# A change to a kernel

A Trainium2 kernel in raw Bass. Each change is traced through the code before it is run; then its result is given, and at the end why.

## The inputs

From the reference program:

~~~python
kernel_name = 'mk_adj_resnorm_d2_adj_r2_974245'
_drawn_inputs = setup_inputs
def setup_inputs(seed: int=0):
    np.random.seed(seed)
    _w = jnp.asarray
    def _rec_inputs():
        import jax
        import jax.numpy as jnp
        _gk = jax.random.key(seed)
        x = -0.0005207 + 1.001 * jax.random.normal(jax.random.fold_in(_gk, 1), (8192, 128), jnp.float32)
        _a = jax.random.bernoulli(jax.random.fold_in(_gk, 2), 0.000244141, (8192, 8192))
        _a = jnp.logical_or(_a, jnp.eye(8192, dtype=bool))
        _af = _a.astype(jnp.float32)
        _af = _af * jax.random.uniform(jax.random.fold_in(_gk, 3), (8192, 8192), jnp.float32, 0.05, 1)
        adj = _af
        return (x, adj)
    x, adj = _rec_inputs()
    def _L0_gnn_setup():
        import jax, jax.numpy as jnp
        import numpy as np
        ALPHA = 0.1
        N, F = (8192, 128)
        key = jax.random.key(seed)
        k1, k2, k3 = jax.random.split(key, 3)
        x = jax.random.normal(k1, (N, F), dtype=jnp.float32)
        adj = jax.random.uniform(k2, (N, N), dtype=jnp.float32)
        h = jax.random.normal(k3, (N, F), dtype=jnp.float32)
        return {'x': x, 'adj': adj, 'h': h}
    _L0_gnn_all = _L0_gnn_setup()
    _L0_gnn_in = {k: v for k, v in _L0_gnn_all.items() if k in ('h',)}
    del _L0_gnn_all
    def _L1_gnn_setup():
        import jax, jax.numpy as jnp
        import numpy as np
        N = 6144
        F_IN = 128
        F_OUT = 128
        key = jax.random.key(seed)
        k1, k2, k3, k4, k5, k6, k7 = jax.random.split(key, 7)
        stdv = 1.0 / np.sqrt(F_OUT)
        return {'feats': jax.random.normal(k1, (N, F_IN), dtype=jnp.float32), 'node_adj': jax.random.normal(k2, (N, N), dtype=jnp.float32), 'edge_adj': jax.random.normal(k3, (N, N), dtype=jnp.float32), 'node_weight': jax.random.uniform(k4, (2 * F_IN, F_OUT), dtype=jnp.float32, minval=-stdv, maxval=stdv), 'node_bias': jax.random.uniform(k5, (F_OUT,), dtype=jnp.float32, minval=-stdv, maxval=stdv), 'edge_weight': jax.random.uniform(k6, (F_IN, F_OUT), dtype=jnp.float32, minval=-stdv, maxval=stdv), 'edge_bias': jax.random.uniform(k7, (F_OUT,), dtype=jnp.float32, minval=-stdv, maxval=stdv)}
    _L1_gnn_all = _L1_gnn_setup()
    _L1_gnn_in = {k: v for k, v in _L1_gnn_all.items() if k in ('node_weight', 'node_bias', 'edge_weight', 'edge_bias')}
    del _L1_gnn_all
    return {'x': x, 'adj': adj, 'L0_gnn_h': _L0_gnn_in['h'], 'L1_gnn_node_weight': _L1_gnn_in['node_weight'], 'L1_gnn_node_bias': _L1_gnn_in['node_bias'], 'L1_gnn_edge_weight': _L1_gnn_in['edge_weight'], 'L1_gnn_edge_bias': _L1_gnn_in['edge_bias']}
def setup_inputs(seed=0):
    import zlib
    import numpy as np
    out = dict(_drawn_inputs(seed))
    spreads = {}
    factors = {}
    for name, (base, spread) in spreads.items():
        noise = np.random.default_rng([zlib.crc32(name.encode()), seed]).standard_normal(out[name].shape)
        drawn = base * np.exp(spread * noise) if base else spread * noise
        out[name] = jnp.asarray(drawn.astype(out[name].dtype))
    for name, factor in factors.items():
        out[name] = (out[name] * factor).astype(out[name].dtype)
    return out
~~~

## The kernel

This version passes the check below. Parts that the changes do not touch are left out, as marked.

~~~python
import concourse.bass as bass
from concourse import mybir
from contextlib import ExitStack
def two_layer_graph_kernel(nc, x, adj, h, wn, bn, we, be, out, x1_rows):
    fp32, bf16, fp16 = mybir.dt.float32, mybir.dt.bfloat16, mybir.dt.float16
    i32, u32 = mybir.dt.int32, mybir.dt.uint32
    ALU = mybir.AluOpType
    ACT = mybir.ActivationFunctionType
    AX = mybir.AxisListType
    P = 128
    N, F = x.shape
    ALPHA, EPS = 0.1, 1e-5
    TILES = N // P
    RING = 4
    LAST = TILES // RING
    SEG = 64
    SEGS = N // SEG
    K1 = 16
    K2 = 8
    BLOCKS = 3
    ITEMS = BLOCKS * P
    GATHERS = [BLOCKS, BLOCKS - 1] * (RING // 2)
    EDGES = (BLOCKS - 1) * P + P // 2
    PARTS = 4
    PW = N // PARTS
    LIFT = 2.0 ** 20
    LARGE = 3.0e38
    SEG_ROW, SEG_NO = range(2)
    FIELDS = 6
    COLUMN, ROW, VALUE = range(3)
    CW = 512
    CB = CW // P
    SLOTS = 4
    TURNS = N // CW // SLOTS
# ... lines 35 to 42 left out
    with ctx:
        def sb(name, shape, dt=fp32):
            return ctx.enter_context(nc.sbuf_tensor(name, shape, dt))
        def pair(name, shape, dt=fp32):
            return [sb(f"{name}{i}", shape, dt) for i in range(2)]
        def ring(name, shape, dt=fp32):
            return [sb(f"{name}{s}", shape, dt) for s in range(RING)]
        def sem(name):
            return ctx.enter_context(nc.semaphore(name))
        ident = sb("ident", [P, P])
        ones = sb("ones", [P, P])
        before = sb("before", [P, P])
        place_no = sb("place_no", [P, K1 + ITEMS], fp16)
        row_no = sb("row_no", [P, P])
# ... lines 57 to 62 left out
        A = pair("adj", [P, N])
# ... lines 64 to 84 left out
        val = pair("val", [P, BLOCKS, K2])
        col = pair("col", [P, BLOCKS, K2], u32)
        held2 = pair("held2_", [P, BLOCKS, K2])
        not_own = pair("not_own", [P, BLOCKS, K2])
        held3 = pair("held3_", [P, BLOCKS, K2])
        left = pair("left", [P, BLOCKS, K2])
        entry2 = pair("entry2_", [P, BLOCKS, K2, FIELDS], bf16)
        place2 = pair("place2_", [P, BLOCKS, K2 + ITEMS], bf16)
        rec2 = pair("rec2_", [P, BLOCKS, FIELDS])
        edge = pair("edge", [P, BLOCKS, 3])
        edge_col = ring("edge_col", [P, BLOCKS], u32)
        edges = sb("edges", [P, TILES, BLOCKS, 3])
        columns = sb("columns", [P, TILES, BLOCKS], u32)
        diag_val = sb("diag_val", [P, TILES, 1])
        diag_pos = sb("diag_pos", [P, TILES, 1])
        deg = sb("deg", [P, TILES, 1])
        cnt = sb("cnt", [P, TILES, BLOCKS])
        largest = sb("largest", [P, TILES, 1])
        ends1 = sb("ends1", [P, TILES, 1])
        ends2 = sb("ends2", [P, TILES, BLOCKS])
        least = sb("least", [P, TILES, 1])
        G = ring("gathered", [P, BLOCKS, F])
        pick = pair("pick", [P, BLOCKS + 1, 2, P])
        X1 = sb("X1", [P, TILES, F])
        X1_turns = X1[:, :, :].rearrange("p (u s) f -> p u s f", s=RING)
# ... lines 110 to 112 left out
        node = pair("node", [P, F])
        stats = pair("stats", [P, 6])
# ... lines 115 to 122 left out
        bank = [ctx.enter_context(nc.psum_tensor(f"bank{i}", [P, 512], fp32)) for i in range(8)]
# ... lines 124 to 129 left out
        proj2 = bank[4:6]
# ... lines 131 to 157 left out
            ("edge_col2_ready", "x1_tile_ready", "pick2_ready", "sums2_ready", "sumsT2_ready", "proj2_ready", "node_ready",
             "var2_ready", "std2_ready", "result_ready", "norm2_step", "scale2_step")]
        columns_ready = sem("columns_ready")
# ... lines 161 to 165 left out
        def need(eng, s, value):
            if not isinstance(value, int) or value > 0:
                eng.wait_ge(s, value)
        def hold(eng, s, value):
            if not isinstance(value, int) or value > 0:
                eng.wait_ge(s, value)
                eng.sem_inc(wait_carrier, 1)
        def of(turn, j, lag):
            t = turn * RING + (j - lag)
            if isinstance(t, int) and not 0 <= t < TILES:
                return None
            return t, (j - lag) % RING, turn + (j - lag) // RING
        def steps(eng, step, lag):
            for j in range(2 * RING):
                step(j // RING, j % RING)
            with eng.Fori(2, LAST) as turn:
                for j in range(RING):
                    step(turn, j)
            for j in range(lag):
                step(LAST + j // RING, j % RING)
# ... lines 186 to 199 left out
                 "node_ready", "var_ready", "std_ready", "tile_done", "step"]
        S = {l: {n: sem(f"general_{n}_{l}") for n in names} for l in (1, 2)}
# ... lines 202 to 204 left out
        def _(sp):
            def loads(turn, j):
                if now := of(turn, j, 0):
                    t, s, _ = now
                    i = s % 2
                    for q in range(PARTS):
                        hold(sp, converted, t * PARTS + (q + 1 - 2 * PARTS))
                        sp.dma_start(A[i][:, q * PW:(q + 1) * PW], adj_tiles[:, t, q * PW:(q + 1) * PW])\
                            .then_inc(adj_landed[i][q], 16)
                if now := of(turn, j, 3):
                    t, s, _ = now
                    hold(sp, var_ready, t - (RING - 1))
                    sp.dma_start(xt[s][:, :], x_blocks[:, t, :]).then_inc(rows_landed[s], 16)
                    sp.dma_start(ht[s][:, :], h_blocks[:, t, :]).then_inc(rows_landed[s], 16)
            steps(sp, loads, 3)
            sp.dma_start(Wn, wn.rearrange("(a p) f -> p a f", p=P)).then_inc(weights_landed, 16)
            sp.dma_start(We, we).then_inc(weights_landed, 16)
            sp.dma_start(bn_row, bn.rearrange("(a f) -> a f", a=1)).then_inc(weights_landed, 16)
            sp.dma_start(be_row, be.rearrange("(a f) -> a f", a=1)).then_inc(weights_landed, 16)
            with sp.Fori(0, LAST) as u:
                hold(sp, x1_ready, u * RING + RING)
                sp.dma_start(x1_turns[:, u, :, :], X1_turns[:, u, :, :]).then_inc(x1_landed, 16)
            with sp.Fori(0, TILES) as t:
                hold(sp, result_ready, t + 1)
                sp.dma_start(out_blocks[:, t, :], X1[:, t, :]).then_inc(out_landed, 16)
            sp.wait_ge(out_landed, 16 * TILES)
            sp.wait_ge(verdict_ready, 1)
            general = sp.value_load(verdict[0:1, 0:1], min_val=0, max_val=1)
            with sp.If(general > 0):
                sp.dma_start(gX, x_blocks).then_inc(g_blocks_landed, 16)
                sp.dma_start(gH, h_blocks).then_inc(g_blocks_landed, 16)
                for l in (1, 2):
                    if l == 2:
                        sp.wait_ge(S[1]["chunk_transposed"], CHUNK0 + TILES * TURNS * SLOTS)
                    sp.sem_inc(S[l]["chunk_transposed"], CHUNK0)
                    with sp.Fori(0, TILES) as t:
                        with sp.Fori(0, TURNS) as u:
                            for s in range(SLOTS):
                                sp.wait_ge(S[l]["chunk_transposed"], (t * TURNS + u) * SLOTS + (s + 1))
                                sp.dma_start(chunk[s], adj_chunks[:, t, u, s, :]).then_inc(chunk_landed[l][s], 16)
                        if l == 2:
                            sp.wait_ge(S[2]["tile_done"], t + 1)
                            sp.dma_start(out_blocks[:, t, :], gH[:, t, :]).then_inc(g_out_landed, 16)
                sp.wait_ge(g_out_landed, 16 * TILES)
        @block.gpsimd
        def _(pool):
# ... lines 251 to 275 left out
            def apart(t, s, own):
                i = s % 2
                for q in range(PARTS):
                    hold(pool, adj_landed[i][q], own * 32 + (s // 2 * 16 + 16))
                hold(pool, diag_ready, t - 1)
                own_block = A[i][:, :].rearrange("p (b c) -> p b c", c=P)[:, t, :]
                gp.tensor_tensor(diag[i][:, :], own_block, ident[:, :], ALU.mult).then_inc(diag_step, 1)
                hold(pool, diag_step, t + 1)
                gp.tensor_tensor(own_block, own_block, diag[i][:, :], ALU.subtract).then_inc(diag_apart, 1)
            def segment_entries(t, i):
                hold(pool, top_ready, t + 1)
                hold(pool, packed1_ready, t - 1)
                gp.tensor_tensor(entry1[i][:, :, SEG_ROW], my_row[:, :], held[i][:, :], ALU.mult)
                gp.tensor_copy(entry1[i][:, :, SEG_NO], top[i][:, :]).then_inc(entry1_ready, 1)
            def segment_gather(t, i, s):
                hold(pool, rec1_ready, t + 1)
# ... lines 292 to 300 left out
                gp.tensor_tensor(own_col[i][:, :], own_col[i][:, :], rec1[i][:, :, SEG_ROW], ALU.add)
                gp.tensor_tensor(base[:, :], base[:, :], base_step[:, :], ALU.add).then_inc(base_step_done, 1)
                hold(pool, index_step, 3 * t + 2)
                gp.tensor_scalar(seg_index[i][:, :], seg_at[i][:, :], 0.0, None, ALU.max).then_inc(index_step, 1)
                hold(pool, index_step, 3 * t + 3)
                for b in range(BLOCKS):
                    gp.indirect_dma_start(
                        out=segs[i][:, b, :], out_offset=None, in_=adj_segments,
                        in_offset=bass.IndirectOffsetOnAxis(ap=seg_index[i][:, b:b + 1], axis=0),
                        bounds_check=N * SEGS - 1, oob_is_err=False).then_inc(segs_gathered[s], 16)
            def edge_gather(t, i, s):
                hold(pool, rec2_ready, t + 1)
                q, e = rec2[i], edge[i]
                gp.tensor_scalar(e[:, :, COLUMN], q[:, :, 1], float(SEG), float(-SEG), ALU.mult, ALU.add)
                gp.tensor_tensor(e[:, :, VALUE], q[:, :, 3], q[:, :, 4], ALU.add).then_inc(edge_step, 1)
                gp.tensor_copy(e[:, :, ROW], q[:, :, 0])
                hold(pool, edge_step, 2 * t + 1)
                gp.tensor_tensor(e[:, :, COLUMN], e[:, :, COLUMN], q[:, :, 2], ALU.add)
                gp.tensor_tensor(e[:, :, VALUE], e[:, :, VALUE], q[:, :, 5], ALU.add).then_inc(edge_step, 1)
                hold(pool, acc_ready, t - (RING - 1))
                hold(pool, edge_step, 2 * t + 2)
                gp.tensor_copy(edges[:, t, :, :], e[:, :, :])
                gp.tensor_scalar(edge_col[s][:, :], e[:, :, COLUMN], 0.0, None, ALU.max).then_inc(edge_ready, 1)
                hold(pool, edge_ready, t + 1)
                for b in range(BLOCKS):
                    gp.indirect_dma_start(
                        out=G[s][:, b, :], out_offset=None, in_=x,
                        in_offset=bass.IndirectOffsetOnAxis(ap=edge_col[s][:, b:b + 1], axis=0),
                        bounds_check=N - 1, oob_is_err=False).then_inc(gathered[s], 16)
            def layer1(turn, j):
                if now := of(turn, j, -1):
                    apart(*now)
                if now := of(turn, j, 1):
                    segment_gather(now[0], now[1] % 2, now[1])
                if now := of(turn, j, 3):
                    edge_gather(now[0], now[1] % 2, now[1])
                if now := of(turn, j, 0):
                    segment_entries(now[0], now[1] % 2)
# ... lines 339 to 341 left out
            with pool.Fori(2, LAST - 1) as turn:
                for j in range(RING):
                    layer1(turn, j)
            for j in range(RING + 3):
                layer1(LAST - 1 + j // RING, j % RING)
            pool.wait_ge(edge_ready, TILES)
            column = edges[:, :, :, COLUMN]
            gp.tensor_scalar(column, column, 0.0, None, ALU.max).then_inc(columns_ready, 1)
            pool.wait_ge(columns_ready, 1)
            last_block = edges[:, :, BLOCKS - 1, COLUMN].rearrange("p (u i) -> p u i", i=2)
            gp.tensor_tensor(last_block[:, :, 0], last_block[:, :, 0], last_block[:, :, 1], ALU.add)\
                .then_inc(columns_ready, 1)
            pool.wait_ge(columns_ready, 2)
            gp.tensor_copy(columns[:, :, :], column).then_inc(columns_ready, 1)
            pool.wait_ge(columns_ready, 3)
            def next_columns(t, s):
                hold(pool, sums2_ready, t - (RING - 1))
                gp.tensor_copy(edge_col[s][:, :], columns[:, t, :]).then_inc(edge_col2_ready, 1)
            def layer2(turn, j):
                if now := of(turn, j, -1):
                    next_columns(*now[:2])
                t, s, _ = of(turn, j, 0)
                hold(pool, sums2_ready, t - (RING - 1) + (s + 1) % 2)
                hold(pool, edge_col2_ready, t + 1)
                for b in range(GATHERS[s]):
                    gp.indirect_dma_start(
                        out=G[s][:, b, :], out_offset=None, in_=x1_rows,
                        in_offset=bass.IndirectOffsetOnAxis(ap=edge_col[s][:, b:b + 1], axis=0),
                        bounds_check=N - 1, oob_is_err=False).then_inc(gathered2[s], 16)
            pool.wait_ge(acc_ready, TILES)
            next_columns(0, 0)
            pool.wait_ge(x1_landed, 16 * LAST)
            for j in range(2 * RING):
                layer2(j // RING, j % RING)
            with pool.Fori(2, LAST - 1) as turn:
                for j in range(RING):
                    layer2(turn, j)
            for j in range(RING):
                layer2(LAST - 1, j)
        @block.tensor
        def _(pe):
            pe.wait_ge(const_ready, 17)
            def segments_before(t, s):
                i = s % 2
                need(pe, top_ready, t + 1)
                nc.tensor.matmul(counts[i][:, 0:1], before[:, :], deg[:, t, :], start=True, stop=True)\
                    .then_inc(counts1_ready, 1)
            def edges_before(t, s):
                i = s % 2
                need(pe, edges_found, t + 1)
                nc.tensor.matmul(edge_counts[i], before[:, :], cnt[:, t, :], start=True, stop=False)
                for b in range(1, BLOCKS):
                    last = nc.tensor.matmul(edge_counts[i][:, b:BLOCKS], ones[:, :], cnt[:, t, 0:BLOCKS - b],
                                            start=False, stop=(b == BLOCKS - 1))
                last.then_inc(counts2_ready, 1)
            def segment_list(t, s):
                i = s % 2
                need(pe, place1_ready, t + 1)
                need(pe, entry1_ready, t + 1)
                need(pe, rec1_ready, t - 1)
                for b in range(BLOCKS):
                    for k in range(K1):
                        at = K1 - k + b * P
                        last = nc.tensor.matmul(packed1[i][:, 2 * b:2 * b + 2], place1[i][:, at:at + P],
                                                entry1[i][:, k, :], start=(k == 0), stop=(k == K1 - 1))
                last.then_inc(packed1_ready, 1)
            def edge_list(t, s):
                i = s % 2
# ... lines 410 to 412 left out
                for to in range(BLOCKS):
                    for b in range(BLOCKS):
                        for k in range(K2):
                            at = K2 - k + to * P - (P // 2 if to == BLOCKS - 1 and i == 1 else 0)
                            last = nc.tensor.matmul(packed2[i][:, FIELDS * to:FIELDS * (to + 1)],
                                                    place2[i][:, b, at:at + P], entry2[i][:, b, k, :],
                                                    start=(b == 0 and k == 0),
                                                    stop=(b == BLOCKS - 1 and k == K2 - 1))
                last.then_inc(packed2_ready, 1)
            def row_sums(t, s, own):
                i = s % 2
                need(pe, gathered[s], own * (16 * BLOCKS) + 16 * BLOCKS)
                need(pe, pick_ready, t + 1)
                need(pe, diag_pick_ready, t + 1)
                need(pe, rows_landed[s], own * 32 + 32)
                need(pe, var_ready, t - 1)
                for b in range(BLOCKS):
                    nc.tensor.matmul(acc1[i][:, 0:F], pick[i][:, b, 1, :], G[s][:, b, :],
                                     start=(b == 0), stop=False)
                nc.tensor.matmul(acc1[i][:, 0:F], pick[i][:, BLOCKS, 1, :], xt[s][:, :], start=False, stop=True)\
                    .then_inc(acc_ready, 1)
            def layer1(turn, j):
                if now := of(turn, j, 4):
                    row_sums(*now)
                if now := of(turn, j, 0):
                    segments_before(*now[:2])
                if now := of(turn, j, 2):
                    edges_before(*now[:2])
                if now := of(turn, j, 0):
                    segment_list(*now[:2])
                if now := of(turn, j, 2):
                    edge_list(*now[:2])
            steps(pe, layer1, 4)
            pe.wait_ge(weights_landed, 64)
            def layer2(turn, j):
                if now := of(turn, j, 0):
                    t, s, own = now
                    i = s % 2
                    need(pe, gathered2[s], own * (16 * GATHERS[s]) + 16 * GATHERS[s])
                    need(pe, x1_tile_ready, t + 1)
                    need(pe, pick2_ready, t + 1)
                    need(pe, sumsT2_ready, t - 1)
                    for b in range(BLOCKS):
                        rows = G[s - i] if b == BLOCKS - 1 else G[s]
                        nc.tensor.matmul(sums2[i][:, 0:2 * P], rows[:, b, :], pick[i][:, b, :, :],
                                         start=(b == 0), stop=False)
                    nc.tensor.matmul(sums2[i][:, 0:2 * P], x1_tile[i], pick[i][:, BLOCKS, :, :],
                                     start=False, stop=True).then_inc(sums2_ready, 1)
                if now := of(turn, j, 1):
                    t, s, _ = now
                    i = s % 2
                    need(pe, sumsT2_ready, t + 1)
                    need(pe, var2_ready, t - 1)
                    node, edge_out = proj2[i][:, 0:F], proj2[i][:, F:2 * F]
                    nc.tensor.matmul(node, sumsT2[i][:, 0, :], Wn[:, 0, :], start=True, stop=False)
                    nc.tensor.matmul(node, ones[0:1, :], bn_row, start=False, stop=True)
                    nc.tensor.matmul(edge_out, sumsT2[i][:, 1, :], We, start=True, stop=False)
                    nc.tensor.matmul(edge_out, ident[:, :], X1[:, t, :], start=False, stop=False)
                    nc.tensor.matmul(edge_out, ones[0:1, :], be_row, start=False, stop=True)\
                        .then_inc(proj2_ready, 1)
            steps(pe, layer2, 1)
            pe.wait_ge(bad_ready, 1)
            nc.tensor.matmul(judged[:, 0:1], ones[:, :], bad_any[:, :], start=True, stop=True).then_inc(judged_ready, 1)
            pe.wait_ge(verdict_ready, 1)
            general = pe.value_load(verdict[0:1, 0:1], min_val=0, max_val=1)
            with pe.If(general > 0):
                pe.wait_ge(g_blocks_landed, 32)
                pe.wait_ge(zero_ready, 1)
                for l in (1, 2):
                    q = S[l]
                    rows = gX if l == 1 else gX1
                    if l == 2:
                        pe.wait_ge(S[1]["tile_done"], TILES)
                    def transposes(n, s, u_turn):
                        pe.wait_ge(chunk_landed[l][s], 16 * u_turn + 16)
                        pe.wait_ge(q["adjT_ready"], n + (ADJT0 - 1))
                        for b in range(CB):
                            last = nc.tensor.transpose(tp[s % 2][:, b * P:(b + 1) * P],
                                                       chunk[s][:, b * P:(b + 1) * P], ident[:, :])
                        last.then_inc(q["chunk_transposed"], 1)
                    def products(n, s, u):
                        pe.wait_ge(q["adjT_ready"], n + (ADJT0 + 1))
                        if l == 2:
                            pe.wait_ge(q["masks_ready"], n + 1)
                        parts = [adjT] if l == 1 else [adjT, posT, negT]
                        for b in range(CB):
                            for a, part in enumerate(parts):
                                last = nc.tensor.matmul(acc[a][:, 0:F], part[s % 2][:, b * P:(b + 1) * P],
                                                        rows[:, u * (SLOTS * CB) + (s * CB + b), :],
                                                        start=False, stop=False, skip_group_check=True)
                        last.then_inc(q["adjT_used"], 1)
                    with pe.Fori(0, TILES) as t:
                        pe.wait_ge(q["acc_free"], t + 1)
# ... lines 506 to 516 left out
                        for a in range(1 if l == 1 else 3):
                            last = nc.tensor.matmul(acc[a][:, 0:F], zero, ident[:, :], start=False, stop=True,
                                             skip_group_check=True)
                        last.then_inc(q["acc_ready"], 1)
                        if l == 2:
                            pe.wait_ge(q["sums_ready"], t + 1)
                            for a in range(3):
                                last = nc.tensor.transpose(tail[:, a * P:(a + 1) * P], sums[:, a, :], ident[:, :])
                            last.then_inc(q["sumsT_made"], 1)
                            pe.wait_ge(q["sumsT_ready"], t + 1)
                            nc.tensor.matmul(proj[:, 0:F], sumsT[:, 1, :], Wn[:, 0, :], start=True, stop=False)
# ... lines 528 to 533 left out
        def _(act):
            act.wait_ge(const_ready, 17)
            def first_magnitudes(t, s, own):
                i = s % 2
                need(act, diag_apart, t + 1)
                need(act, diag_ready, t)
                nc.scalar.activation(discard[:, :], diag[i][:, :], ACT.Copy,
                                     accum_out=diag_val[:, t, :]).then_inc(diag_ready, 1)
                need(act, folded, t - 1)
                magnitudes(t, i, 0)
            def magnitudes(t, i, q):
                nc.scalar.activation(mag[i][:, q * PW:(q + 1) * PW], A[i][:, q * PW:(q + 1) * PW], ACT.Abs,
                                     scale=LIFT).then_inc(converted, 1)
            def diagonal_pick(t, s):
                i = s % 2
                need(act, acc_ready, t - 1)
                nc.scalar.activation(pick[i][:, BLOCKS, 1, :], ident[:, :], ACT.Copy, scale=diag_val[:, t, :])\
                    .then_inc(diag_pick_ready, 1)
            def segment_records(t, s):
                i = s % 2
                need(act, packed1_ready, t + 1)
                need(act, entry2_ready, t - 1)
                nc.scalar.activation(rec1[i][:, :, :], packed1[i][:, 0:2 * BLOCKS].rearrange("p (b c) -> p b c", c=2),
                                     ACT.Copy).then_inc(rec1_ready, 1)
            def edge_records(t, s):
                i = s % 2
                need(act, packed2_ready, t + 1)
                need(act, edge_ready, t - 1)
                packed = packed2[i][:, 0:FIELDS * BLOCKS].rearrange("p (b c) -> p b c", c=FIELDS)
                nc.scalar.activation(rec2[i][:, 0:BLOCKS - 1, :], packed[:, 0:BLOCKS - 1, :], ACT.Copy)
                nc.scalar.activation(rec2[i][:, BLOCKS - 1, :], packed[:, BLOCKS - 1, :], ACT.Copy,
                                     scale=half[:, i:i + 1]).then_inc(rec2_ready, 1)
            def deviation(t, s):
                i = s % 2
                need(act, var_ready, t + 1)
                nc.scalar.activation(std[i][:, :], mv[i][:, 1:2], ACT.Sqrt, bias=eps[:, :]).then_inc(std_ready, 1)
# ... lines 570 to 591 left out
            for j in range(RING + 4):
                layer1(LAST - 1 + j // RING, j % RING)
            def layer2(turn, j):
                if now := of(turn, j, 0):
                    t, s, _ = now
                    i = s % 2
                    need(act, sums2_ready, t - 1)
                    nc.scalar.activation(x1_tile[i], X1[:, t, :], ACT.Copy)
                    for kind, scale in enumerate((diag_pos, diag_val)):
                        last = nc.scalar.activation(pick[i][:, BLOCKS, kind, :], ident[:, :], ACT.Copy,
                                                    scale=scale[:, t, :])
                    last.then_inc(x1_tile_ready, 1)
                if now := of(turn, j, 1):
                    t, s, _ = now
                    i = s % 2
                    need(act, sums2_ready, t + 1)
                    nc.scalar.activation(sumsT2[i], sums2[i][:, 0:2 * P].rearrange("p (a i) -> p a i", a=2),
                                         ACT.Copy).then_inc(sumsT2_ready, 1)
                if now := of(turn, j, 2):
                    t, s, _ = now
                    i = s % 2
                    need(act, proj2_ready, t + 1)
                    need(act, var2_ready, t - 1)
                    nc.scalar.activation(node[i][:, :], proj2[i][:, 0:F], ACT.Relu).then_inc(node_ready, 1)
                if now := of(turn, j, 3):
                    t, s, _ = now
                    i = s % 2
                    need(act, var2_ready, t + 1)
                    nc.scalar.activation(std[i][:, :], mv[i][:, 1:2], ACT.Sqrt, bias=eps[:, :]).then_inc(std2_ready, 1)
            act.wait_ge(x1_ready, TILES)
            act.wait_ge(diag_pos_ready, 1)
            steps(act, layer2, 3)
            act.wait_ge(verdict_ready, 1)
            general = act.value_load(verdict[0:1, 0:1], min_val=0, max_val=1)
            with act.If(general > 0):
                for l in (1, 2):
                    q = S[l]
                    act.sem_inc(q["adjT_ready"], ADJT0)
                    act.sem_inc(q["adjT_used"], USED0)
                    with act.Fori(0, TILES) as t:
                        with act.Fori(0, TURNS) as u:
                            for s in range(SLOTS):
                                n = (t * TURNS + u) * SLOTS + s
                                act.wait_ge(q["chunk_transposed"], n + (CHUNK0 + 1))
# ... lines 636 to 638 left out
                        if l == 2:
                            act.wait_ge(q["proj_ready"], t + 1)
                            nc.scalar.activation(g_node[:, :], proj[:, 0:F], ACT.Relu).then_inc(q["node_ready"], 1)
                        act.wait_ge(q["var_ready"], t + 1)
                        nc.scalar.activation(g_std[:, :], g_mv[:, 1:2], ACT.Sqrt, bias=eps[:, :]).then_inc(q["std_ready"], 1)
        @block.vector
        def _(dve):
            ve = nc.vector
            dve.wait_ge(const_ready, 17)
            FOLDS = 4
# ... lines 649 to 661 left out
            def filled_segments(t, s):
                i = s % 2
                need(dve, folded, t + 1)
                ve.scalar_tensor_tensor(filled[:, :], seg_max[i][:, :], 0.0, seg_no[:, :], ALU.is_gt, ALU.mult)\
                    .then_inc(scan_step, 1)
            def last_8(t, s):
                i = s % 2
                hold(dve, entry1_ready, t - 1)
                hold(dve, scan_step, 4 * t + 1)
                ve.max(top[i][:, 0:8], filled[:, :]).then_inc(scan_step, 1)
            def without_8(t, s):
                i = s % 2
                hold(dve, scan_step, 4 * t + 2)
                ve.match_replace(rest[:, :], top[i][:, 0:8], filled[:, :], 0.0).then_inc(scan_step, 1)
            def next_8(t, s):
                i = s % 2
                hold(dve, scan_step, 4 * t + 3)
                ve.max(top[i][:, 8:16], rest[:, :]).then_inc(scan_step, 1)
            def how_many(t, s):
                i = s % 2
                need(dve, scan_step, 4 * t + 4)
                ve.tensor_scalar(held[i][:, :], top[i][:, :], 0.0, 0.0, ALU.is_gt, ALU.add,
                                 accum_out=deg[:, t, :]).then_inc(top_ready, 1)
            def largest_8(t, s, own):
                i = s % 2
                hold(dve, segs_gathered[s], own * (16 * BLOCKS) + 16 * BLOCKS)
                for b in range(BLOCKS):
                    last = ve.max(val[i][:, b, :], segs[i][:, b, :])
                last.then_inc(found_step, 1)
                ve.tensor_reduce(least[:, t, :], segs[i][:, :, :], AX.XY, ALU.min)
            def where(t, s):
                i = s % 2
                hold(dve, found_step, 4 * t + 1)
                for b in range(BLOCKS):
                    last = ve.max_index(col[i][:, b, :], val[i][:, b, :], segs[i][:, b, :])
                last.then_inc(found_step, 1)
                ve.scalar_tensor_tensor(held2[i][:, :, :], val[i][:, :, :], 0.0,
                                        in_use[i][:, :].unsqueeze(2).to_broadcast([P, BLOCKS, K2]),
                                        ALU.is_gt, ALU.mult).then_inc(found_step, 1)
            def other_than_diagonal(t, s):
                i = s % 2
                need(dve, found_step, 4 * t + 2)
                ve.tensor_tensor(not_own[i][:, :, :], col[i][:, :, :],
                                 own_col[i][:, :].unsqueeze(2).to_broadcast([P, BLOCKS, K2]),
                                 ALU.not_equal).then_inc(found_step, 1)
                ve.tensor_reduce(largest[:, t, :], val[i][:, :, :], AX.XY, ALU.max)
                need(dve, found_step, 4 * t + 3)
                ve.tensor_reduce(cnt[:, t, :], held2[i][:, :, :], AX.X, ALU.add)
            def entries_held(t, s):
                i = s % 2
                need(dve, found_step, 4 * t + 4)
                ve.tensor_tensor(held3[i][:, :, :], held2[i][:, :, :], not_own[i][:, :, :], ALU.mult)\
                    .then_inc(edges_found, 1)
            def segment_places(t, s):
                i = s % 2
                need(dve, counts1_ready, t + 1)
                ve.tensor_tensor(ends1[:, t, :], counts[i][:, 0:1], deg[:, t, :], ALU.add)
                need(dve, packed1_ready, t - 1)
                ve.tensor_scalar(place1[i][:, :], place_no[:, :], counts[i][:, 0:1], None, ALU.is_equal)\
                    .then_inc(place1_ready, 1)
            def edge_entries(t, s):
                i = s % 2
                e = entry2[i]
                need(dve, edges_found, t + 1)
                ve.tensor_tensor(left[i][:, :, :], val[i][:, :, :], held3[i][:, :, :], ALU.mult).then_inc(entry2_step, 1)
                need(dve, packed2_ready, t - 1)
                for field in (SEG_ROW, SEG_NO):
                    ve.tensor_tensor(e[:, :, :, field], rec1[i][:, :, field:field + 1].to_broadcast([P, BLOCKS, K2]),
                                     held3[i][:, :, :], ALU.mult)
                ve.tensor_tensor(e[:, :, :, 2], col[i][:, :, :], held3[i][:, :, :], ALU.mult)
            def value_part(t, s, part):
                i = s % 2
                need(dve, entry2_step, 5 * t + (2 * part - 5))
                ve.tensor_copy(entry2[i][:, :, :, part], left[i][:, :, :]).then_inc(entry2_step if part < 5 else entry2_ready, 1)
            def value_left(t, s, part):
                i = s % 2
                need(dve, entry2_step, 5 * t + (2 * part - 4))
                ve.tensor_tensor(left[i][:, :, :], left[i][:, :, :], entry2[i][:, :, :, part], ALU.subtract)\
                    .then_inc(entry2_step, 1)
            def edge_places(t, s):
                i = s % 2
                need(dve, counts2_ready, t + 1)
                ve.tensor_tensor(ends2[:, t, :], edge_counts[i], cnt[:, t, :], ALU.add)
                need(dve, packed2_ready, t - 1)
                for b in range(BLOCKS):
                    last = ve.tensor_scalar(place2[i][:, b, :], place_no[:, K1 - K2:K1 + ITEMS],
                                            edge_counts[i][:, b:b + 1], None, ALU.is_equal)
                last.then_inc(place2_ready, 1)
            def value_picks(t, s):
                i = s % 2
                need(dve, edge_ready, t + 1)
                need(dve, acc_ready, t - 1)
                for b in range(BLOCKS):
                    last = ve.tensor_scalar(pick[i][:, b, 1, :], row_no[:, :], edges[:, t, b, ROW:ROW + 1],
                                            edges[:, t, b, VALUE:VALUE + 1], ALU.is_equal, ALU.mult)
                last.then_inc(pick_ready, 1)
            def moments(t, s):
                i = s % 2
                need(dve, acc_ready, t + 1)
                ve.scalar_tensor_tensor(r[i][:, :], acc1[i][:, 0:F], 1.0 - ALPHA, xt[s][:, :],
                                        ALU.mult, ALU.add).then_inc(norm_step, 1)
                need(dve, norm_step, 3 * t + 1)
                ve.scalar_tensor_tensor(r[i][:, :], ht[s][:, :], ALPHA, r[i][:, :],
                                        ALU.mult, ALU.add).then_inc(norm_step, 1)
                need(dve, norm_step, 3 * t + 2)
                ve.bn_stats(stats[i][:, :], r[i][:, :]).then_inc(norm_step, 1)
                hold(dve, norm_step, 3 * t + 3)
                ve.bn_aggr(mv[i][:, :], stats[i][:, :]).then_inc(var_ready, 1)
            def scaled(t, s):
                i = s % 2
                need(dve, std_ready, t + 1)
                ve.reciprocal(rstd[i][:, :], std[i][:, :]).then_inc(scale_step, 1)
                need(dve, scale_step, t + 1)
                ve.tensor_scalar(X1[:, t, :], r[i][:, :], mv[i][:, 0:1], rstd[i][:, :],
                                 ALU.subtract, ALU.mult).then_inc(x1_ready, 1)
            def layer1(turn, j):
                new = of(turn, j, 0)
# ... lines 779 to 809 left out
                    segment_places(*new[:2])
                if old:
                    value_part(*old[:2], 4)
                if now := of(turn, j, 3):
                    value_picks(*now[:2])
                if old:
                    value_left(*old[:2], 4)
                    edge_places(*old[:2])
                    value_part(*old[:2], 5)
            steps(dve, layer1, 5)
            dve.wait_ge(diag_ready, TILES)
            ve.tensor_scalar(diag_pos[:, :, 0], diag_val[:, :, 0], 0.0, None, ALU.is_gt).then_inc(diag_pos_ready, 1)
            def both_picks(t, s):
                i = s % 2
                need(dve, sums2_ready, t - 1)
                for b in range(BLOCKS):
                    ve.tensor_scalar(pick[i][:, b, 0, :], row_no[:, :], edges[:, t, b, ROW:ROW + 1], None, ALU.is_equal)
                    last = ve.tensor_scalar(pick[i][:, b, 1, :], row_no[:, :], edges[:, t, b, ROW:ROW + 1],
                                            edges[:, t, b, VALUE:VALUE + 1], ALU.is_equal, ALU.mult)
                last.then_inc(pick2_ready, 1)
            def moments2(t, s):
                i = s % 2
                need(dve, node_ready, t + 1)
                ve.tensor_tensor(r[i][:, :], node[i][:, :], proj2[i][:, F:2 * F], ALU.add).then_inc(norm2_step, 1)
                need(dve, norm2_step, 2 * t + 1)
                ve.bn_stats(stats[i][:, :], r[i][:, :]).then_inc(norm2_step, 1)
                hold(dve, norm2_step, 2 * t + 2)
                ve.bn_aggr(mv[i][:, :], stats[i][:, :]).then_inc(var2_ready, 1)
            def scaled2(t, s):
                i = s % 2
                need(dve, std2_ready, t + 1)
                ve.reciprocal(rstd[i][:, :], std[i][:, :]).then_inc(scale2_step, 1)
                need(dve, scale2_step, t + 1)
                ve.tensor_scalar(X1[:, t, :], r[i][:, :], mv[i][:, 0:1], rstd[i][:, :],
                                 ALU.subtract, ALU.mult).then_inc(result_ready, 1)
            def layer2(turn, j):
                if now := of(turn, j, 0):
                    both_picks(*now[:2])
                if now := of(turn, j, 4):
                    scaled2(*now[:2])
                if now := of(turn, j, 3):
                    moments2(*now[:2])
            steps(dve, layer2, 4)
            dve.wait_ge(edges_found, TILES)
            everywhere = ALU.max
            ve.tensor_reduce(bad[:, 0:1], deg[:, :, 0], AX.X, everywhere)
            ve.tensor_reduce(bad[:, 1:2], largest[:, :, 0], AX.X, everywhere)
            ve.tensor_reduce(bad[:, 2:3], cnt[:, :, :], AX.XY, everywhere)
            ve.tensor_reduce(bad[:, 3:4], ends1[:, :, 0], AX.X, everywhere)
            ve.tensor_reduce(bad[:, 4:5], ends2[:, :, :], AX.XY, everywhere)
            ve.tensor_reduce(bad[:, 5:6], least[:, :, 0], AX.X, ALU.min)
            ve.tensor_reduce(bad[:, 6:7], diag_val[:, :, 0], AX.X, ALU.min).then_inc(verdict_step, 1)
            dve.wait_ge(verdict_step, 1)
            ve.tensor_scalar(bad[:, 0:1], bad[:, 0:1], float(K1), None, ALU.is_ge)
# ... lines 864 to 866 left out
            ve.tensor_scalar(bad[:, 4:5], bad[:, 4:5], float(EDGES), None, ALU.is_gt)
            ve.tensor_scalar(bad[:, 5:7], bad[:, 5:7], 0.0, None, ALU.is_lt).then_inc(verdict_step, 1)
            dve.wait_ge(verdict_step, 2)
            ve.tensor_reduce(bad_any[:, :], bad[:, 0:7], AX.X, ALU.add).then_inc(bad_ready, 1)
            dve.wait_ge(judged_ready, 1)
            ve.tensor_scalar(verdict[:, :], judged[0:1, 0:1], 0.0, None, ALU.is_gt).then_inc(verdict_ready, 1)
            dve.wait_ge(verdict_ready, 1)
            general = dve.value_load(verdict[0:1, 0:1], min_val=0, max_val=1)
            with dve.If(general > 0):
                dve.wait_ge(g_blocks_landed, 32)
                nc.vector.memset(zero, 0.0).then_inc(zero_ready, 1)
                for l in (1, 2):
                    q = S[l]
                    dve.sem_inc(q["acc_free"], FREE0)
                    STEPS = 4
                    with dve.Fori(0, TILES) as t:
                        done = [0]
                        def step(ins):
                            done[0] += 1
                            ins.then_inc(q["step"], 1)
                            dve.wait_ge(q["step"], t * STEPS + done[0])
                        if l == 2:
                            with dve.Fori(0, TURNS) as u:
                                for s in range(SLOTS):
# ... lines 891 to 894 left out
                                    nc.vector.tensor_scalar(negT[s % 2], adjT[s % 2], 0.0, None, ALU.is_lt)\
                                        .then_inc(q["masks_ready"], 1)
                        dve.wait_ge(q["acc_ready"], t + 1)
                        if l == 1:
                            step(nc.vector.scalar_tensor_tensor(g_r[:, :], acc[0][:, 0:F], 1.0 - ALPHA, gX[:, t, :],
# ... lines 900 to 902 left out
                        else:
                            for a in range(3):
                                last = nc.vector.tensor_copy(sums[:, a, :], acc[a][:, 0:F])
                            last.then_inc(q["sums_ready"], 1)
                            dve.wait_ge(q["sumsT_made"], t + 1)
                            nc.vector.tensor_copy(sumsT, tail[:, 0:3 * P].rearrange("p (a i) -> p a i", a=3))\
                                .then_inc(q["sumsT_ready"], 1)
                            dve.wait_ge(q["node_ready"], t + 1)
                            step(nc.vector.tensor_tensor(g_r[:, :], g_node[:, :], proj[:, F:2 * F], ALU.add))
                            step(nc.vector.tensor_tensor(g_r[:, :], g_r[:, :], gX1[:, t, :], ALU.add))
# ... lines 913 to 922 left out
_INS = ["x", "adj", "L0_gnn_h", "L1_gnn_node_weight", "L1_gnn_node_bias", "L1_gnn_edge_weight", "L1_gnn_edge_bias"]
def kernel(**inputs):
# ... lines 925 to 930 left out
    for name in _INS:
        a = _np.ascontiguousarray(inputs[name])
        arrays[f"in_{name}"] = a
        args.append(nc.dram_tensor(f"in_{name}", a.shape, _mybir.dt.from_np(a.dtype), kind="ExternalInput").ap())
    shape = inputs["x"].shape
    args.append(nc.dram_tensor("out_0", shape, _mybir.dt.float32, kind="ExternalOutput").ap())
    args.append(nc.dram_tensor("x1_rows", shape, _mybir.dt.float32, kind="Internal").ap())
# ... lines 938 to 941 left out
~~~

## The check

Each version is built for the chip and then run in the instruction-level simulator with its race detector on. The run must end, and the outputs must be finite and agree with the reference within bounds. A version can fail by a data race, a semaphore race, a deadlock, NaN or inf, wrong values, a read of memory that it has not written, or a refusal by the build. The simulator fills memory that was never written with NaN and refuses most reads of bytes that still belong to an earlier tile.

## Change 1, to the kernel above

~~~diff
--- before.py
+++ after.py
@@ -94,7 +94,6 @@
         edge = pair("edge", [P, BLOCKS, 3])
         edge_col = ring("edge_col", [P, BLOCKS], u32)
         edges = sb("edges", [P, TILES, BLOCKS, 3])
-        columns = sb("columns", [P, TILES, BLOCKS], u32)
         diag_val = sb("diag_val", [P, TILES, 1])
         diag_pos = sb("diag_pos", [P, TILES, 1])
         deg = sb("deg", [P, TILES, 1])
@@ -351,15 +350,7 @@
             last_block = edges[:, :, BLOCKS - 1, COLUMN].rearrange("p (u i) -> p u i", i=2)
             gp.tensor_tensor(last_block[:, :, 0], last_block[:, :, 0], last_block[:, :, 1], ALU.add)\
                 .then_inc(columns_ready, 1)
-            pool.wait_ge(columns_ready, 2)
-            gp.tensor_copy(columns[:, :, :], column).then_inc(columns_ready, 1)
-            pool.wait_ge(columns_ready, 3)
-            def next_columns(t, s):
-                hold(pool, sums2_ready, t - (RING - 1))
-                gp.tensor_copy(edge_col[s][:, :], columns[:, t, :]).then_inc(edge_col2_ready, 1)
             def layer2(turn, j):
-                if now := of(turn, j, -1):
-                    next_columns(*now[:2])
                 t, s, _ = of(turn, j, 0)
                 hold(pool, sums2_ready, t - (RING - 1) + (s + 1) % 2)
                 hold(pool, edge_col2_ready, t + 1)
@@ -368,16 +359,8 @@
                         out=G[s][:, b, :], out_offset=None, in_=x1_rows,
                         in_offset=bass.IndirectOffsetOnAxis(ap=edge_col[s][:, b:b + 1], axis=0),
                         bounds_check=N - 1, oob_is_err=False).then_inc(gathered2[s], 16)
-            pool.wait_ge(acc_ready, TILES)
-            next_columns(0, 0)
             pool.wait_ge(x1_landed, 16 * LAST)
-            for j in range(2 * RING):
-                layer2(j // RING, j % RING)
-            with pool.Fori(2, LAST - 1) as turn:
-                for j in range(RING):
-                    layer2(turn, j)
-            for j in range(RING):
-                layer2(LAST - 1, j)
+            steps(pool, layer2, 0)
         @block.tensor
         def _(pe):
             pe.wait_ge(const_ready, 17)
@@ -467,7 +450,6 @@
                     nc.tensor.matmul(node, sumsT2[i][:, 0, :], Wn[:, 0, :], start=True, stop=False)
                     nc.tensor.matmul(node, ones[0:1, :], bn_row, start=False, stop=True)
                     nc.tensor.matmul(edge_out, sumsT2[i][:, 1, :], We, start=True, stop=False)
-                    nc.tensor.matmul(edge_out, ident[:, :], X1[:, t, :], start=False, stop=False)
                     nc.tensor.matmul(edge_out, ones[0:1, :], be_row, start=False, stop=True)\
                         .then_inc(proj2_ready, 1)
             steps(pe, layer2, 1)
@@ -601,6 +583,8 @@
                         last = nc.scalar.activation(pick[i][:, BLOCKS, kind, :], ident[:, :], ACT.Copy,
                                                     scale=scale[:, t, :])
                     last.then_inc(x1_tile_ready, 1)
+                if now := of(turn, j, -2):
+                    edge_columns(*now[:2])
                 if now := of(turn, j, 1):
                     t, s, _ = now
                     i = s % 2
@@ -618,9 +602,22 @@
                     i = s % 2
                     need(act, var2_ready, t + 1)
                     nc.scalar.activation(std[i][:, :], mv[i][:, 1:2], ACT.Sqrt, bias=eps[:, :]).then_inc(std2_ready, 1)
+            def edge_columns(t, s):
+                need(act, sums2_ready, t - (RING - 1))
+                nc.scalar.activation(edge_col[s][:, :], edges[:, t, :, COLUMN], ACT.Copy).then_inc(edge_col2_ready, 1)
+            act.wait_ge(columns_ready, 2)
+            act.wait_ge(acc_ready, TILES)
+            edge_columns(0, 0)
+            edge_columns(1, 1)
             act.wait_ge(x1_ready, TILES)
             act.wait_ge(diag_pos_ready, 1)
-            steps(act, layer2, 3)
+            for j in range(2 * RING):
+                layer2(j // RING, j % RING)
+            with act.Fori(2, LAST - 1) as turn:
+                for j in range(RING):
+                    layer2(turn, j)
+            for j in range(RING + 3):
+                layer2(LAST - 1 + j // RING, j % RING)
             act.wait_ge(verdict_ready, 1)
             general = act.value_load(verdict[0:1, 0:1], min_val=0, max_val=1)
             with act.If(general > 0):
@@ -819,36 +816,65 @@
             steps(dve, layer1, 5)
             dve.wait_ge(diag_ready, TILES)
             ve.tensor_scalar(diag_pos[:, :, 0], diag_val[:, :, 0], 0.0, None, ALU.is_gt).then_inc(diag_pos_ready, 1)
-            def both_picks(t, s):
+            def picks(t, s, blocks, kind):
                 i = s % 2
                 need(dve, sums2_ready, t - 1)
-                for b in range(BLOCKS):
-                    ve.tensor_scalar(pick[i][:, b, 0, :], row_no[:, :], edges[:, t, b, ROW:ROW + 1], None, ALU.is_equal)
-                    last = ve.tensor_scalar(pick[i][:, b, 1, :], row_no[:, :], edges[:, t, b, ROW:ROW + 1],
-                                            edges[:, t, b, VALUE:VALUE + 1], ALU.is_equal, ALU.mult)
-                last.then_inc(pick2_ready, 1)
+                for b in blocks:
+                    row = edges[:, t, b, ROW:ROW + 1]
+                    if kind == 0:
+                        last = ve.tensor_scalar(pick[i][:, b, 0, :], row_no[:, :], row, None, ALU.is_equal)
+                    else:
+                        last = ve.tensor_scalar(pick[i][:, b, 1, :], row_no[:, :], row,
+                                                edges[:, t, b, VALUE:VALUE + 1], ALU.is_equal, ALU.mult)
+                if kind == 1 and BLOCKS - 1 in blocks:
+                    last.then_inc(pick2_ready, 1)
+            def with_x1(t, s):
+                i = s % 2
+                need(dve, node_ready, t + 1)
+                ve.tensor_tensor(r[i][:, :], X1[:, t, :], proj2[i][:, F:2 * F], ALU.add).then_inc(norm2_step, 1)
+            def with_node(t, s):
+                i = s % 2
+                need(dve, norm2_step, 3 * t + 1)
+                ve.tensor_tensor(r[i][:, :], r[i][:, :], node[i][:, :], ALU.add).then_inc(norm2_step, 1)
+            def statistics(t, s):
+                i = s % 2
+                need(dve, norm2_step, 3 * t + 2)
+                ve.bn_stats(stats[i][:, :], r[i][:, :]).then_inc(norm2_step, 1)
             def moments2(t, s):
                 i = s % 2
-                need(dve, node_ready, t + 1)
-                ve.tensor_tensor(r[i][:, :], node[i][:, :], proj2[i][:, F:2 * F], ALU.add).then_inc(norm2_step, 1)
-                need(dve, norm2_step, 2 * t + 1)
-                ve.bn_stats(stats[i][:, :], r[i][:, :]).then_inc(norm2_step, 1)
-                hold(dve, norm2_step, 2 * t + 2)
+                hold(dve, norm2_step, 3 * t + 3)
                 ve.bn_aggr(mv[i][:, :], stats[i][:, :]).then_inc(var2_ready, 1)
-            def scaled2(t, s):
+            def inverse_deviation(t, s):
                 i = s % 2
                 need(dve, std2_ready, t + 1)
                 ve.reciprocal(rstd[i][:, :], std[i][:, :]).then_inc(scale2_step, 1)
+            def scaled2(t, s):
+                i = s % 2
                 need(dve, scale2_step, t + 1)
                 ve.tensor_scalar(X1[:, t, :], r[i][:, :], mv[i][:, 0:1], rstd[i][:, :],
                                  ALU.subtract, ALU.mult).then_inc(result_ready, 1)
             def layer2(turn, j):
-                if now := of(turn, j, 0):
-                    both_picks(*now[:2])
-                if now := of(turn, j, 4):
-                    scaled2(*now[:2])
-                if now := of(turn, j, 3):
-                    moments2(*now[:2])
+                new = of(turn, j, 0)
+                old = of(turn, j, 3)
+                older = of(turn, j, 4)
+                if older:
+                    inverse_deviation(*older[:2])
+                if old:
+                    with_x1(*old[:2])
+                if new:
+                    picks(*new[:2], range(0, 1), 0)
+                if older:
+                    scaled2(*older[:2])
+                if old:
+                    with_node(*old[:2])
+                if new:
+                    picks(*new[:2], range(1, BLOCKS), 0)
+                if old:
+                    statistics(*old[:2])
+                if new:
+                    picks(*new[:2], range(0, BLOCKS), 1)
+                if old:
+                    moments2(*old[:2])
             steps(dve, layer2, 4)
             dve.wait_ge(edges_found, TILES)
             everywhere = ALU.max
~~~

### Trace

1. The diff, hunk by hunk.
- Declarations: SBUF `columns` [P, TILES, BLOCKS] u32 goes.
- Pool: the copy into `columns`, `next_columns`, and the waits `columns_ready` 2 and 3 and `acc_ready` go. The layer 2 loop becomes `steps(pool, layer2, 0)`.
- PE: the `ident` × `X1[:, t, :]` matmul into `edge_out` (banks 4, 5) goes.
- ACT: `edge_columns` writes `edge_col[s]` at lag -2, with a prologue for tiles 0 and 1 and new loop bounds. It touches `columns_ready`, `acc_ready`, `sums2_ready` and `edge_col2_ready`.
- DVE: `both_picks`, `moments2` and `scaled2` are split and interleaved. `norm2_step` goes from 2 to 3 per tile. `with_x1` reads `X1` and `proj2`.

2. `columns` removed. Its printed uses were the copy and `next_columns`, both gone. `column` is still defined and used for the clamp, and `last_block` is separate. SBUF only shrinks. Some declarations are left out and are not guessed at.

3. Pool loop counts: N=8192, TILES=64, LAST=16. `steps(pool, layer2, 0)` runs tiles 0 to 7, then `Fori(2, 16)` gives 8 to 63, then a tail of zero. That is each tile once. `of(turn, j, 0)` is never None there, so the tuple unpacking holds.

4. Does dropping `pool.wait_ge(acc_ready, TILES)` let layer 2 gathers overwrite `G` while layer 1 matmuls read it? `pool.wait_ge(x1_landed, 16 * LAST)` stays. SP issues turn u only after `x1_ready` ≥ 4u+4, and `scaled` follows `moments`, which waits `acc_ready` t+1. All 64 `row_sums` are therefore complete. Closed by the `x1_landed` wait.

5. ACT prologue. `act.wait_ge(columns_ready, 2)`: the clamp raises it to 1, Pool waits for 1, and the addition on `last_block` raises it to 2. Both writers of COLUMN are complete, and only Pool increments, so value 2 has one meaning. `act.wait_ge(acc_ready, TILES)`: layer 1 gathers read `edge_col`, and PE waits `gathered[s]` before `acc_ready`, so overwriting `edge_col[0]` and `[1]` is ordered after those reads. Can these waits block anything layer 1 still needs from ACT? They follow the ACT layer 1 loop, and Pool needs only `edge_ready` 64 to reach the increments. No cycle.

6. ACT loop counts. Prologue: columns 0 and 1. Unrolled steps 0 to 7 give columns 2 to 9. `Fori(2, 15)` covers steps 8 to 59 and gives columns 10 to 61; the last is 14*4+3+2=61. The tail has j=0 to 6: steps 60 and 61 give 62 and 63, and step 62 asks for tile 64, for which `of` returns None. Each column is written once and `edge_col2_ready` ends at 64. Lags 1, 2 and 3 reach tile 63 at steps 64, 65 and 66, which j=4, 5, 6 cover. Slot numbers: `(j + 2) % 4` at step 10 (turn 2, j 2) gives slot 0 for tile 12, which is right.

7. Is `edge_col[s]` overwritten while the previous gather reads it? For t=12, ACT waits `sums2_ready` ≥ 9, which is tile 8, the previous user of slot 0. PE's tile 8 waited `gathered2[0]` for 2*48+48=144, all three gathers. For t=13 the wait is 10, so tile 9 is complete, whose `gathered2[1]` wait is 2*32+32=96, both gathers. For t ≤ 3 the value is ≤ 0 and the slot is untouched in layer 2. Pool reads only after `edge_col2_ready` ≥ t+1, and increments come from ACT alone, in tile order through its FIFO.

8. Operand legality and values. Input is fp32 [P, 3] with stride 3 in SBUF, output u32 [P, 3] in SBUF, through Copy. ScalarE computes in fp32 and can reach both operands. Are the values exact? Columns are clamped at 0, are whole and are below 8192, so a rounding mode cannot alter them. The Trainium skill does not state a u32 output case for Copy; this leaves a small uncertainty, though no printed rule is broken by the operand.

9. Overwriting `G`. Even t: Pool waits `sums2_ready` ≥ t-2, so tiles t-4 and t-3 are done; tile t-3 is the odd one that borrows `G[s - i]`. Odd t: ≥ t-3, so tile t-4 is done. These lines are unchanged.

10. PE without the X1 matmul. `edge_out` is now `We` with start=True and the bias row with stop=True. The group still opens and closes, and `node` in the same bank has finished before the second start clears bits. The missing term returns in `with_x1`: `X1[:, t, :]` + `proj2[i][:, F:2 * F]`, followed by `node`. The sum is relu(node)+edge+bias+X1, the same set of terms in another order. Rounding differs only slightly.

11. `with_x1` reading. `need(dve, node_ready, t + 1)` follows ACT's Relu, which follows `proj2_ready`, so PE and ACT are both out of bank 4+i for tile t. PE's next write there is tile t+2, which waits `var2_ready` ≥ t+1. That increment comes after `with_x1` through `norm2_step`. No bank meeting. X1 was written by DVE in layer 1; ACT's `x1_ready` 64 wait, then `x1_tile_ready`, `sums2_ready`, `sumsT2_ready`, `proj2_ready` and `node_ready` bring completion back to DVE.

12. `norm2_step` for tile 0 (step 3): `with_x1` makes 1, `with_node` waits 1 and makes 2, `statistics` waits 2 and makes 3, `moments2` waits 3. Tile 30: waits 91, 92, 93. Tile 63: 190, 191, 192. Only one tile uses it per step, so no increment from another tile can fill a wait. `scale2_step` remains one per tile: reciprocal makes t+1, `scaled2` waits t+1.

13. Buffer reuse in DVE at step 10: older=6, old=7, new=10. `rstd[0]` is rewritten by `inverse_deviation(6)`; its last reader `scaled2(4)` ran in step 8. `with_x1(7)` writes `r[1]` before `scaled2(6)` reads `r[0]`: different buffers. Is `scaled2(5)`, the last reader of `r[1]`, past? It ran in step 9 ahead of `with_node(6)`, whose `norm2_step` increment to 20 `statistics(6)` waited for in that step. `moments2(7)` writes `mv[1]`; ACT's read for tile 5 completed before `std2_ready` 6, waited in step 9. `std[0]` for tile 6 is written only after `var2_ready` 7, which follows the reciprocal of tile 4. `scaled2(6)` overwrites X1 tile 6 after `with_x1(6)`, whose completion was waited in step 9; ACT's copy precedes it by the same chain as in step 11.

14. Picks. Kind 0 for block 0, kind 0 for blocks 1 and 2, then kind 1 for all blocks: all six are written. `pick2_ready` is raised only by the last call, once per tile, after the kind 0 writes on the in-order engine. Every call waits `sums2_ready` ≥ t-1, so tile t-2 has left `pick[i]`. In range(1, BLOCKS) kind 0, `BLOCKS - 1 in blocks` holds but `kind == 1` does not, so no early increment.

15. Could the new orders form a cycle? DVE step 10 first needs `std2_ready` 7, from ACT step 9, which needs `var2_ready` 7 from DVE step 9. Next it needs `node_ready` 8, from ACT step 9, which needs PE projection 7 in PE step 8 and sumsT 7 from ACT step 8. ACT step 9 also needs `sums2_ready` 9: tile 8 needs picks from DVE step 8, the x1 tile from ACT step 8, and columns 8 from ACT step 6. The wait of `edge_columns(11)` is `sums2_ready` 8, equal to the one x1 tile 9 already had. Pool gather 9 needs columns from ACT step 7. PE projection 9 in PE step 10 needs `var2_ready` 8, from DVE step 10, which asks only `sums2_ready` 9. Every edge points to earlier work. At the tail, DVE steps 64 to 67 finish older 60 to 63 with no `new`, matching ACT's step 66 for the last deviation.

16. Weighing. No ordering fault, count error or lost term is found. The riskiest new access is ACT's write of `edge_col[s]` two tiles ahead; `need(act, sums2_ready, t - (RING - 1))` closes it. The remaining doubt is the fp32 to u32 Copy on ScalarE. The forecast is that the version passes.

Verdict before the run: it passes the check (chance of passing: 88 in 100).

### Result

The version passed the check.

## Why change 1 passed

A near version failed with a data race:

~~~text
PsumBankConflict: PSUM bank conflict (core 0): Activation READ(bank4) and the earlier DVE READ(bank4) both use PSUM bank 4, partitions 0-31, and nothing orders them: the earlier instruction is DVE instruction #2964 and engine Activation is only synchronized with DVE instructions through #2957.
Prior Instruction I-6768 : DVE TensorTensor wait:S[proj2_ready]>=1 out=[dt.float32@r0_set:[[128, 128], [1, 128]]] in=[dt.float32@X1_set:[[8192, 128], [1, 128]], dt.float32@bank4_set+128:[[512, 128], [1, 128]]] op=AluOpType.add  update:S[norm2_step]++1
[cut]
~~~

From that version to this one:

~~~diff
--- before.py
+++ after.py
@@ -831,9 +831,8 @@
             def with_x1(t, s):
                 i = s % 2
-                need(dve, proj2_ready, t + 1)
+                need(dve, node_ready, t + 1)
                 ve.tensor_tensor(r[i][:, :], X1[:, t, :], proj2[i][:, F:2 * F], ALU.add).then_inc(norm2_step, 1)
             def with_node(t, s):
                 i = s % 2
-                need(dve, node_ready, t + 1)
                 need(dve, norm2_step, 3 * t + 1)
                 ve.tensor_tensor(r[i][:, :], r[i][:, :], node[i][:, :], ALU.add).then_inc(norm2_step, 1)
~~~

The change could most easily have broken in `with_x1`, which reads `proj2[i][:, F:2 * F]` on DVE. ACT's Relu reads `proj2[i][:, 0:F]`, the other columns of the same bank. Disjoint columns do not help: the Trainium skill's page "PSUM — Partial Sum Buffer" states that two engines may not access one bank and 32-partition quadrant at once, reads against reads included. That rule and the message agree.

The line that holds it is `need(dve, node_ready, t + 1)` in `with_x1`. The Relu raises `node_ready` on completion, so ACT has left the bank before DVE enters. PE's next write to that bank is two tiles later and waits `need(pe, var2_ready, t - 1)`.

The near version waited there for `proj2_ready` and moved the `node_ready` wait to `with_node`. Once PE finished, both readers were free. Its message shows this for tile 0: the DVE TensorTensor with `wait:S[proj2_ready]>=1` reads `bank4_set+128`, against an Activation READ of bank4. The ACT instruction is cut from the message, but is likely the Relu, the only printed layer 2 ACT read of `proj2`. The old `moments2` was protected by the same `node_ready` wait.

The trace in hindsight. The forecast was right. Step 11 decided it: it quotes the `node_ready` wait and concludes that PE and ACT are both out of bank 4+i before DVE reads; the near version lacked the ACT half of that. Step 16 ranked the `edge_col` write as the riskiest access. That write is closed by its `sums2_ready` wait, while the near version broke at the bank read. Step 8 left open the fp32 to u32 Copy on ScalarE; the pass settles it for the build and the simulator, and its behaviour on a chip is not run. Step 5 places ACT's new waits after a layer 1 loop that is partly left out; the printed tail of that loop supports it.

To carry over. When an elementwise step is split and its PSUM read moves to another function, check that the wait for the other engine's read of the same bank moves with it, even where the two read different columns.
